# A change to a kernel

A Trainium2 kernel in raw Bass. Each change is traced through the code before it is run; then its result is given, and at the end why.

## The inputs

The reference program's inputs, by name, type and shape:

~~~text
x: float32 [64, 128, 128]
ctx_1024: float32 [64, 77, 128]
L0_attn_w_in: float32 [128, 128]
L0_attn_b_in: float32 [128]
L0_attn_conv_w: float32 [128, 128, 3]
L0_attn_conv_b: float32 [128]
L0_attn_A_log: float32 [128, 16]
L0_attn_D: float32 [128]
L0_attn_w_B: float32 [16, 128]
L0_attn_b_B: float32 [16]
L0_attn_w_C: float32 [16, 128]
L0_attn_b_C: float32 [16]
L0_attn_w_d1: float32 [8, 128]
L0_attn_b_d1: float32 [8]
L0_attn_w_d2: float32 [128, 8]
L0_attn_b_d2: float32 [128]
L0_attn_w_out: float32 [128, 128]
L0_attn_b_out: float32 [128]
L0_xattn_Wq: float32 [1024, 128]
L0_xattn_bq: float32 [1024]
L0_xattn_Wkv: float32 [2048, 128]
L0_xattn_bkv: float32 [2048]
L0_xattn_Wo: float32 [128, 1024]
L0_xattn_bo: float32 [128]
L0_ffn_w1: float32 [128, 512]
L0_ffn_b1: float32 [512]
L0_ffn_w2: float32 [512, 128]
L0_ffn_b2: float32 [128]
L1_attn_g1: float32 [128]
L1_attn_Wq: float32 [1024, 128]
L1_attn_Wkv: float32 [128, 128]
L1_attn_Wout: float32 [128, 1024]
L1_attn_g2: float32 [128]
L1_xattn_Wq: float32 [128, 128]
L1_xattn_bq: float32 [128]
L1_xattn_Wk: float32 [128, 128]
L1_xattn_bk: float32 [128]
L1_xattn_Wv: float32 [128, 128]
L1_xattn_bv: float32 [128]
L1_ffn_w1_w: float32 [512, 128]
L1_ffn_w1_s: float32 [512]
L1_ffn_w2_w: float32 [512, 128]
L1_ffn_w2_s: float32 [512]
L1_ffn_h1_w: float32 [512, 512]
L1_ffn_h1_s: float32 [512]
L1_ffn_h2_w: float32 [512, 512]
L1_ffn_h2_s: float32 [512]
L1_ffn_w3_w: float32 [128, 512]
L1_ffn_w3_s: float32 [128]
~~~

## The kernel

This version passes the check below. Parts that the changes do not touch are left out, as marked.

~~~python
from contextlib import ExitStack
import numpy as np
import concourse.bass as bass
from concourse import mybir
F32 = mybir.dt.float32
BF16 = mybir.dt.bfloat16
I32 = mybir.dt.int32
ALU = mybir.AluOpType
ACT = mybir.ActivationFunctionType
AX = mybir.AxisListType.X
BATCH, SEQ, C, CTX = 64, 128, 128, 77
TOK, CTOK = BATCH * SEQ, BATCH * CTX
EPS = 1e-5
STATES, RANK = 16, 8
HEADS, DH = 16, 64
PAIRS = HEADS // 2
FF = 512
FC = FF // 128
# ... lines 19 to 23 left out
    def step(self, name):
        assert self.steps[self.turn] == name, (self.steps[self.turn], name)
        self.turn = (self.turn + 1) % len(self.steps)
        return self.sem, 1
    def at(self, name, r):
        return self.sem, len(self.steps) * r + self.steps.index(name) + 1
def begun(r):
    return not isinstance(r, int) or r >= 0
def at_columns(eng, first, n):
    return bass.ds(first if isinstance(first, int) else eng.snap(first), n)
def wait_all(eng, *marks):
    marks = [(sem, v if isinstance(v, int) else eng.snap(v)) for sem, v in marks]
    for sem, v in marks:
        eng.wait_ge(sem, v)
# ... lines 38 to 48 left out
    NB = 4
    G = BATCH // NB
    N = NB * SEQ
# ... lines 52 to 56 left out
        def sb(name, shape, dt=F32):
            return ctx.enter_context(nc.sbuf_tensor("a_" + name, shape, dt))
        def ps(name, shape=(128, 512), dt=F32):
            return ctx.enter_context(nc.psum_tensor("a_" + name, list(shape), dt))
        def tr(name, steps):
            return Track(nc, ctx, "a_" + name, steps)
        xf = sb("xf", [128, 2, N])
        xt = sb("xt", [128, 2, N])
        xo = sb("xo", [128, 2, N])
# ... lines 66 to 68 left out
        f3 = sb("f3", [128, N])
# ... lines 70 to 85 left out
        t1 = sb("t1", [128, N])
        t2 = sb("t2", [128, N])
        t3 = sb("t3", [128, N])
        decay = [ps("decay0"), ps("decay1")]
        pc = [ps("pc0"), ps("pc1")]
        py = ps("py")
# ... lines 92 to 95 left out
        load_t = ctx.enter_context(nc.semaphore("a_load_t"))
        store = ctx.enter_context(nc.semaphore("a_store"))
# ... lines 98 to 101 left out
        vf = tr("vf", "sum sub ssum csum csub cssum clip")
        sf = tr("sf", "sq lnv rstd h conv csq clnv crstd e1 ln1 sg1 e2 ln2 sg2 bc hi absz ez lz relu mid")
        pef = tr("pef", "mean var h conv bc z")
# ... lines 105 to 187 left out
                def step(g, p, front, main, tail):
                    q = 1 - p
                    for k in range(SLOTS):
                        if main:
                            r = SLOTS * g + k
                            if k == 0:
                                pool.wait_ge(*gf.at("u", g))
                            pool.wait_ge(spread[k % 4], 16 * (4 * g + k // 4 + 1))
                            if begun(r - 4):
                                pool.wait_ge(*vs.at("scan", r - 4))
                            gp.tensor_tensor(bx[:, k % 4, :], bcopy[:, k % 4, :], drive_u[:, p, :],
                                             ALU.mult).then_inc(*bxt.step("bx"))
                        if tail and k == 4:
                            pool.wait_ge(*vt.at("y", g - 1))
                            gp.tensor_tensor(t1[:], t1[:], gate[:, q, :], ALU.mult).then_inc(*gt.step("gated"))
                        lead(front_pool, g, p, k, front)
# ... lines 204 to 217 left out
                def step(g, p, front, main, tail):
                    q = 1 - p
                    for k in range(SLOTS):
                        if u := unit(g, p, k, 1, main, tail):
                            gu, pu, j, r = u
                            if j == 0:
                                pe.wait_ge(*gf.at("lo", gu))
                            if begun(r - 2):
                                pe.wait_ge(*vs.at("prod", r - 2))
                            mm(pc[j % 2][:], S["sel"][:, STATES + j, :], bc3[:, pu, :], start=True, stop=True
                               ).then_inc(*pec.step("c"))
                        sum_y(g, p, k, main, tail)
                        if tail:
                            tail_pe(k, g - 1, q)
                        lead(front_pe, g, p, k, front)
# ... lines 233 to 408 left out
                        V.tensor_reduce(small[:, 0, :], b4(xf[:, q, :]), AX, ALU.add).then_inc(*vf.step("sum"))
# ... lines 410 to 466 left out
        def ps(name):
            return ctx.enter_context(nc.psum_tensor("p_" + name, [128, 512], F32))
        pwo = [ps("wo0"), ps("wo1")]
        pao = [ps("ao0"), ps("ao1")]
        pf3 = ps("f3")
# ... lines 472 to 475 left out
        made = Track(nc, ctx, "p_made", "wo ao xv at0 at1 yb0 yb1 f3")
# ... lines 477 to 517 left out
                V.tensor_scalar(cs3[:], S["center"], W["s3"], None, ALU.mult).then_inc(*vmade.step("cs3"))
# ... lines 519 to 537 left out
                V.tensor_copy(S["c_bo"], pxv[:, 128:130]).then_inc(*vmade.step("xv"))
# ... lines 539 to 548 left out
                V.tensor_copy(W["f3"], pf3[:]).then_inc(*vmade.step("f3"))
                dve.wait_ge(*vmade.at("f3", 0))
def cross_phase(nc, S, W):
    NB = 2
    G = BATCH // NB
    N = NB * SEQ
# ... lines 555 to 561 left out
        def sb(name, shape, dt=F32):
            return ctx.enter_context(nc.sbuf_tensor("b_" + name, shape, dt))
        def ps(name, width=512):
            return ctx.enter_context(nc.psum_tensor("b_" + name, [128, width], F32))
        def tr(name, steps):
            return Track(nc, ctx, "b_" + name, steps)
        xf = sb("xf", [128, 2, N])
        cf = sb("cf", [128, 2, NC])
        xt = sb("xt", [128, 2, N])
        xo = sb("xo", [128, 2, N])
        xs = sb("xs", [128, 2, N])
        ones = sb("ones", [128, N])
        yy = sb("yy", [128, 2, NB, HEADS, CTX])
        vv = sb("vv", [CTX, 2, NB, HEADS * DH])
# ... lines 576 to 579 left out
        pn = sb("pn", [128, 2, 2 * UW])
        pt_sb = sb("pt_sb", [CTX, 2, QH * SEQ])
        attn = sb("attn", [128, 2, PAIRS, N])
        t1 = sb("t1", [128, N])
        t2 = sb("t2", [128, N])
        t3 = sb("t3", [128, N])
        pscore = ps("pscore", 1024)
        ptr = [ps("ptr0"), ps("ptr1")]
        pattn = ps("pattn")
        py = ps("py")
# ... lines 590 to 593 left out
        load_t = ctx.enter_context(nc.semaphore("b_load_t"))
        store = ctx.enter_context(nc.semaphore("b_store"))
# ... lines 596 to 603 left out
        pea = tr("pea", "a")
# ... lines 605 to 610 left out
        peo = tr("peo", "out var")
        so = tr("so", "sq ln rstd")
        vo = tr("vo", "sum out")
# ... lines 614 to 659 left out
                def step(g, p, front, main, tail):
                    q = 1 - p
                    for d in range(SLOTS):
                        if u := unit(g, p, d, 0, main, tail):
                            _, _, j, r = u
                            pool.wait_ge(*vsum.at("inv", r))
                            if begun(r - 2):
                                pool.wait_ge(*pet.at("t", r - 2))
                            gp.tensor_tensor(heads(pn[:, j % 2, :]), heads(e[:, j % 2, :]), over(inv[:, j % 2, :], CTX),
                                             ALU.mult).then_inc(*pnt.step("n"))
                        if front and d == 1:
                            pool.wait_ge(load, 16 * g + 32)
                            if begun(g - 1):
                                pool.wait_ge(*pes.at("s", SLOTS * g - 1))
                            gp.tensor_tensor(xs[:, q, :], xf[:, q, :], ones[:], ALU.add).then_inc(*xst.step("x"))
# ... lines 675 to 829 left out
                            V.scalar_tensor_tensor(out=t1[:], in0=pout[:, 0:N], scalar=S["c_bo"][:, 0:1], in1=xt[:, q, :],
                                                   op0=ALU.add, op1=ALU.add).then_inc(*vo.step("sum"))
# ... lines 832 to 845 left out
    NB = 4
    G = BATCH // NB
    N = NB * SEQ
# ... lines 849 to 852 left out
        def sb(name, shape, dt=F32):
            return ctx.enter_context(nc.sbuf_tensor("c_" + name, shape, dt))
        def ps(name):
            return ctx.enter_context(nc.psum_tensor("c_" + name, [128, 512], F32))
        def tr(name, steps):
            return Track(nc, ctx, "c_" + name, steps)
        xf = sb("xf", [128, 2, N])
        xt = sb("xt", [128, 2, N])
        xo = sb("xo", [128, 2, N])
# ... lines 862 to 870 left out
        t1 = sb("t1", [128, N])
        t2 = sb("t2", [128, N])
        t3 = sb("t3", [128, N])
        ph = [ps("ph0"), ps("ph1")]
        po = [ps("po0"), ps("po1")]
# ... lines 876 to 879 left out
        load_t = ctx.enter_context(nc.semaphore("c_load_t"))
        store = ctx.enter_context(nc.semaphore("c_store"))
# ... lines 882 to 890 left out
        so = tr("so", "sq ln rstd")
        vo = tr("vo", "out")
        vobround = tr("vobround", "o")
        vsum = tr("vsum", "s")
        peo = tr("peo", "center var")
# ... lines 896 to 1061 left out
def causal_phase(nc, S, W):
    NB = 2
    G = BATCH // NB
    N = NB * SEQ
    SLOTS = 8
    UNITS = SLOTS // 2
    QP = PAIRS // 2
# ... lines 1069 to 1071 left out
    with ExitStack() as ctx:
        def sb(name, shape, dt=F32):
            return ctx.enter_context(nc.sbuf_tensor("d_" + name, shape, dt))
        def ps(name, width=512):
            return ctx.enter_context(nc.psum_tensor("d_" + name, [128, width], F32))
        def tr(name, steps):
            return Track(nc, ctx, "d_" + name, steps)
        xf = sb("xf", [128, 2, N])
        xt = sb("xt", [128, 2, N])
        xo = sb("xo", [128, 2, N])
        xn = sb("xn", [128, N])
        u2 = sb("u2", [128, N])
        u3 = sb("u3", [128, N])
        sq = sb("sq", [128, 2, 2 * N])
# ... lines 1086 to 1093 stand in the diff
        den = sb("den", [128, QP * SEQ])
        attn = sb("attn", [128, 2, PAIRS, N])
        t1 = sb("t1", [128, N])
# ... lines 1097 to 1104 stand in the diff
        load = ctx.enter_context(nc.semaphore("d_load"))
        load_t = ctx.enter_context(nc.semaphore("d_load_t"))
        store = ctx.enter_context(nc.semaphore("d_store"))
        made = tr("made", "ones shift full keep")
        pef = tr("pef", "var v")
        sf = tr("sf", "sq ln rstd")
        vf = tr("vf", "xn v")
        pep = tr("pep", "p")
        pen = tr("pen", "n")
        sqt = tr("sqt", "sq")
        vmx = tr("vmx", "max")
        spt = tr("spt", "ln rstd")
        vpt = tr("vpt", "unit")
# ... lines 1118 to 1124 stand in the diff
        so = tr("so", "sq ln rstd sq2 ln2 rstd2")
        vo = tr("vo", "norm sum out")
        QUERY = {2: (1, 0), 3: (1, 1), 5: (1, 2), 7: (1, 3), 1: (0, 4)}
        LENGTH = {3: (1, 0), 4: (1, 1), 6: (1, 2), 0: (0, 3), 2: (0, 4)}
        UNIT = {4: (1, 0), 5: (1, 1), 7: (1, 2), 1: (0, 3), 3: (0, 4)}
        def piece(table, g, p, k, front, main):
            ahead, i = table.get(k, (0, -1))
            if i < 0 or not (front if ahead else main):
                return None
            gu, pu = (g + 1, 1 - p) if ahead else (g, p)
            return gu, pu, i, PIECES * gu + i, (pu + i) % 2
        def scored(g, k, main):
            return (k // 2, UNITS * g + k // 2) if main and k % 2 == 0 else None
        def summed(g, p, k, main, tail):
            if k % 2 == 0:
                return None
            if k == 1:
                return (g - 1, 1 - p, UNITS - 1, UNITS * g - 1) if tail else None
            return (g, p, (k - 3) // 2, UNITS * g + (k - 3) // 2) if main else None
        with nc.Block() as block:
            @block.sync
            def _(sp):
                def step(g, p, front, main, tail):
# ... lines 1148 to 1164 left out
                    if tail:
                        back = at_columns(sp, (g - 1) * N, N)
                        sp.wait_ge(*vo.at("out", g - 1))
                        sp.dma_start(xres[:, back], xo[:, q, :]).then_inc(store, 16)
                sp.dma_start(xf[:, 0, :], xres[:, 0:N]).then_inc(load, 16)
                drive(sp, G, step)
                sp.wait_ge(store, 16 * G)
# ... lines 1172 to 1178 stand in the diff
                gp.affine_select(out=keep[:], in_=keep[:], pattern=[[1, SEQ]], compare_op=ALU.is_ge, fill=0.0, base=0,
                                 channel_multiplier=-1).then_inc(*made.step("keep"))
                pool.wait_ge(*made.at("keep", 0))
                def step(g, p, front, main, tail):
                    for j in range(UNITS):
                        if main:
                            r = UNITS * g + j
                            for odd in range(2):
                                pool.wait_ge(*ext.at(f"e{odd}", r))
                                half = pr[:, j % 2, odd, :].rearrange("p (i t) -> p i t", i=QP)
                                gp.tensor_tensor(half, half, keep[:].unsqueeze(1).to_broadcast([128, QP, SEQ]), ALU.mult
                                                 ).then_inc(*gmt.step(f"m{odd}"))
                drive(pool, G, step)
            @block.tensor
            def _(pe):
                mm = nc.tensor.matmul
                pe.wait_ge(*made.at("shift", 0))
                def scores(g, p, j, r):
# ... lines 1197 to 1200 left out
                    for odd in range(2):
                        half = slice(64 * odd, 64 * odd + 64)
# ... lines 1203 to 1206 left out
                def weighted(g, p, j, r):
                    b = j % 2
                    pe.wait_ge(*gmt.at("m1", r))
                    if begun(r - 1):
# ... lines 1211 to 1221 stand in the diff
                    if i == 0:
                        op = mm(pq[bank][:, 0:N], W["ak"], xn[:], start=True, stop=True)
                    else:
                        for j in range(2):
                            c = 2 * (i - 1) + j
                            op = mm(pq[bank][:, N * j:N * (j + 1)], W["aq"][:, 128 * c:128 * (c + 1)], xn[:],
                                    start=True, stop=True)
                    op.then_inc(*pep.step("p"))
                def lengths(gu, pu, i, r, bank):
                    pe.wait_ge(*sqt.at("sq", r))
                    if i == 0:
                        pe.wait_ge(*vf.at("v", gu))
                    else:
                        pe.wait_ge(*vmx.at("max", r - 1))
                    w = N if i == 0 else 2 * N
                    mm(pn[:, 0:w], S["pair"], sq[:, bank, 0:w], start=True, stop=True).then_inc(*pen.step("n"))
                def output(g, q, first):
                    for i in range(first, first + QP):
                        op = mm(pm[:, 0:N], W["ao"][:, 128 * i:128 * (i + 1)], attn[:, q, i, :],
                                start=i == 0, stop=i == PAIRS - 1, skip_group_check=True)
                    op.then_inc(*peo.step("out0" if first == 0 else "out1"))
                def step(g, p, front, main, tail):
                    q = 1 - p
                    for k in range(SLOTS):
                        if u := scored(g, k, main):
# ... lines 1247 to 1280 stand in the diff
                               ).then_inc(*peo.step("var"))
                        if tail and k == 5:
                            pe.wait_ge(*vo.at("sum", g - 1))
                            mm(pm[:, 0:N], S["center"], t1[:], start=True, stop=True, skip_group_check=True
# ... lines 1285 to 1291 left out
            def _(act):
# ... lines 1293 to 1295 left out
                def squares(gu, pu, i, r, bank):
                    w = N if i == 0 else 2 * N
                    act.wait_ge(*pep.at("p", r))
                    if begun(r - 2):
                        act.wait_ge(*pen.at("n", r - 2))
                    A(sq[:, bank, 0:w], pq[bank][:, 0:w], ACT.Square).then_inc(*sqt.step("sq"))
                def roots(gu, pu, i, r, bank):
# ... lines 1303 to 1307 left out
                    A(s, s, ACT.Exp, scale=-0.5, bias=shift[:]).then_inc(*spt.step("rstd"))
                def step(g, p, front, main, tail):
                    q = 1 - p
                    for k in range(SLOTS):
# ... lines 1312 to 1319 stand in the diff
                                act.wait_ge(*pef.at("var", g))
                            A(u2[:], xf[:, q, :], ACT.Square).then_inc(*sf.step("sq"))
                        if front and k == 1:
                            act.wait_ge(*pef.at("var", g + 1))
# ... lines 1324 to 1326 left out
                        if tail and k == 3:
                            act.wait_ge(*peo.at("out1", g - 1))
                            A(t2[:], pm[:, 0:N], ACT.Square).then_inc(*so.step("sq"))
                        if u := scored(g, k, main):
# ... lines 1331 to 1346 stand in the diff
                            if u := piece(UNIT, g, p, k, front, main):
                                roots(*u)
                        if tail and k == 4:
                            act.wait_ge(*peo.at("var", g - 1))
                            A(t3[:], pm[:, N:2 * N], ACT.Ln, bias=S["eps"]).then_inc(*so.step("ln"))
                            act.wait_ge(*so.at("ln", g - 1))
# ... lines 1353 to 1363 left out
            def _(dve):
                V = nc.vector
                SC = V.scalar_tensor_tensor
# ... lines 1367 to 1372 stand in the diff
                            if i == 0:
                                V.tensor_tensor(kn[:, pu, :], pq[bank][:, 0:N], ln[:, bank, 0:N],
                                                ALU.mult).then_inc(*vpt.step("unit"))
# ... lines 1376 to 1378 left out
                        if front and k == 2:
# ... lines 1380 to 1382 left out
                            SC(out=xn[:], in0=xf[:, q, :], scalar=W["g1"], in1=u3[:], op0=ALU.mult, op1=ALU.mult
                               ).then_inc(*vf.step("xn"))
# ... lines 1385 to 1392 stand in the diff
                            w = N if i == 0 else 2 * N
                            low = 1e-24 if i == 0 else 1e-24 / 256
                            dve.wait_ge(*pen.at("n", r))
                            V.tensor_scalar(ln[:, bank, 0:w], pn[:, 0:w], low, None, ALU.max
                                            ).then_inc(*vmx.step("max"))
                        if u := summed(g, p, k, main, tail):
# ... lines 1399 to 1408 stand in the diff
                               ).then_inc(*vo.step("norm"))
# ... lines 1410 to 1420 stand in the diff
    G = BATCH // NB
    N = NB * SEQ
    NC = NB * CTX
    xres = S["x"]
    with ExitStack() as ctx:
        def sb(name, shape, dt=F32):
            return ctx.enter_context(nc.sbuf_tensor("e_" + name, shape, dt))
        def ps(name):
            return ctx.enter_context(nc.psum_tensor("e_" + name, [128, 512], F32))
        def tr(name, steps):
            return Track(nc, ctx, "e_" + name, steps)
        xf = sb("xf", [128, 2, N])
        cf = sb("cf", [128, 2, NC])
        xt = sb("xt", [128, 2, N])
        xo = sb("xo", [128, 2, N])
        qt = sb("qt", [128, 2, N])
        kt = sb("kt", [128, 2, NC])
        vv = sb("vv", [CTX, 3 * 2, NB * 128])
        e = sb("e", [128, NC])
# ... lines 1440 to 1445 stand in the diff
        pk = ps("pk")
# ... lines 1447 to 1449 left out
        po = ps("po")
# ... lines 1451 to 1453 left out
        load_t = ctx.enter_context(nc.semaphore("e_load_t"))
        store = ctx.enter_context(nc.semaphore("e_store"))
        pef = tr("pef", "q k v")
        sf = tr("sf", "q k")
        vf = tr("vf", "v")
        pem = tr("pem", "s t")
        vm = tr("vm", "max sub sum inv")
        sm = tr("sm", "e p")
# ... lines 1462 to 1468 stand in the diff
            return ap.unsqueeze(2).to_broadcast([128, NB, CTX])
        with nc.Block() as block:
            @block.sync
            def _(sp):
                def step(g, p, front, main, tail):
                    q = 1 - p
# ... lines 1475 to 1481 stand in the diff
                        ahead_c = at_columns(sp, (g + 2) * NC, NC)
                        if begun(g):
                            wait_all(sp, (load, 16 * g + 32), (load_c, 16 * g + 32), pef.at("v", g))
# ... lines 1485 to 1497 left out
            def _(pe):
                mm = nc.tensor.matmul
                def step(g, p, front, main, tail):
                    q = 1 - p
                    if main:
# ... lines 1503 to 1505 left out
                        for b in range(NB):
                            op = mm(psc[:, CTX * b:CTX * (b + 1)], qt[:, p, SEQ * b:SEQ * (b + 1)],
# ... lines 1508 to 1521 stand in the diff
                        pe.wait_ge(load_c, 16 * g + 32)
                        if begun(g):
                            pe.wait_ge(*sf.at("k", g))
                            pe.wait_ge(*vf.at("v", g))
# ... lines 1526 to 1543 left out
                def step(g, p, front, main, tail):
                    if main:
                        pool.wait_ge(*vm.at("inv", g))
                        if begun(g - 1):
                            pool.wait_ge(*pem.at("t", g - 1))
                        nc.gpsimd.tensor_tensor(heads(pn[:]), heads(e[:]), over(small[:, 2, :]), ALU.mult
                                                ).then_inc(*gm.step("n"))
                drive(pool, G, step)
            @block.scalar
            def _(act):
                A = nc.scalar.activation
                nc.scalar.preload_act_table_set("natural_log_exp_and_others")
# ... lines 1556 to 1563 stand in the diff
                    if front:
                        act.wait_ge(*pef.at("q", g + 1))
                        A(qt[:, q, :], pq[:], ACT.Identity, bias=W["xbq"]).then_inc(*sf.step("q"))
# ... lines 1567 to 1577 left out
            @block.vector
            def _(dve):
# ... lines 1580 to 1585 stand in the diff
                        V.tensor_reduce(small[:, 0, :], scores, AX, ALU.max).then_inc(*vm.step("max"))
                        dve.wait_ge(*vm.at("max", g))
# ... lines 1588 to 1591 left out
                        V.tensor_reduce(small[:, 1, :], heads(e[:]), AX, ALU.add).then_inc(*vm.step("sum"))
                        dve.wait_ge(*vm.at("sum", g))
                        V.reciprocal(small[:, 2, :], small[:, 1, :]).then_inc(*vm.step("inv"))
                    if front:
                        dve.wait_ge(*pef.at("v", g + 1))
                        V.tensor_copy(vv[:, q, :], pvl[0:CTX, :]).then_inc(*vf.step("v"))
                    if tail:
# ... lines 1599 to 1606 stand in the diff
    G = BATCH // NB
    N = NB * SEQ
    SLOTS = 2 * FC
    xres = S["x"]
    with ExitStack() as ctx:
        def sb(name, shape, dt=F32):
            return ctx.enter_context(nc.sbuf_tensor("f_" + name, shape, dt))
        def ps(name):
            return ctx.enter_context(nc.psum_tensor("f_" + name, [128, 512], F32))
        def tr(name, steps):
            return Track(nc, ctx, "f_" + name, steps)
        xf = sb("xf", [128, 2, N])
        xt = sb("xt", [128, 2, N])
        xo = sb("xo", [128, 2, N])
        th = sb("th", [128, N])
# ... lines 1622 to 1627 stand in the diff
        ph = [ps("ph0"), ps("ph1")]
        po = ps("po")
# ... lines 1630 to 1633 left out
        load_t = ctx.enter_context(nc.semaphore("f_load_t"))
        store = ctx.enter_context(nc.semaphore("f_store"))
        pef = tr("pef", "ab")
        sf = tr("sf", "tanh")
        vf = tr("vf", "half prod")
        pem = tr("pem", "h")
# ... lines 1640 to 1646 stand in the diff
                def step(g, p, front, main, tail):
# ... lines 1648 to 1654 left out
                        sp.dma_start(xf[:, q, :], xres[:, ahead]).then_inc(load, 16)
# ... lines 1656 to 1662 stand in the diff
                        sp.wait_ge(*vo.at("out", g - 1))
                        sp.dma_start(S["out"][:, back], xo[:, q, :]).then_inc(store, 16)
# ... lines 1665 to 1667 left out
            def _(pe):
                mm = nc.tensor.matmul
                def step(g, p, front, main, tail):
                    q = 1 - p
                    for k in range(SLOTS):
# ... lines 1673 to 1682 left out
                        if main:
# ... lines 1684 to 1693 left out
                                op = mm(ph[k % 2][:], w[:, i, 128 * c:128 * (c + 1)], src, start=i == 0, stop=i == FC - 1)
# ... lines 1695 to 1706 stand in the diff
                            mm(pv[:], S["mean"], t2[:], start=True, stop=True).then_inc(*peo.step("var"))
                drive(pe, G, step)
            @block.scalar
            def _(act):
                A = nc.scalar.activation
                nc.scalar.preload_act_table_set("gelu_and_others")
                def step(g, p, front, main, tail):
                    for k in range(SLOTS):
# ... lines 1715 to 1719 left out
                        if main:
# ... lines 1721 to 1723 left out
                            if k == FC and begun(g - 1):
                                act.wait_ge(*peo.at("out", g - 1))
# ... lines 1726 to 1733 stand in the diff
                            A(t3[:], pv[:], ACT.Ln, bias=S["eps"]).then_inc(*so.step("ln"))
                            act.wait_ge(*so.at("ln", g - 1))
                            A(t3[:], t3[:], ACT.Exp, scale=-0.5).then_inc(*so.step("rstd"))
# ... lines 1737 to 1739 left out
            def _(dve):
                V = nc.vector
                def step(g, p, front, main, tail):
                    q = 1 - p
                    for k in range(SLOTS):
                        if front and k >= FC:
# ... lines 1746 to 1750 left out
                            V.scalar_tensor_tensor(out=th[:], in0=th[:], scalar=1.0, in1=pab[0][:],
                                                   op0=ALU.add, op1=ALU.mult).then_inc(*vf.step("half"))
# ... lines 1753 to 1763 stand in the diff
    with ExitStack() as ctx:
        eye = ctx.enter_context(nc.sbuf_tensor("s_eye", [96, 32], F32))
# ... lines 1766 to 1768 left out
        wo = ctx.enter_context(nc.sbuf_tensor("s_wo", [128, 128], F32))
        pd = ctx.enter_context(nc.psum_tensor("s_pd", [128, 512], F32))
        po = ctx.enter_context(nc.psum_tensor("s_po", [128, 512], F32))
        loaded = ctx.enter_context(nc.semaphore("s_loaded"))
        made = Track(nc, ctx, "s_made", "p")
        vmade = Track(nc, ctx, "s_vmade", "sel eps bz neg wd cw cb")
        amade = Track(nc, ctx, "s_amade", "a")
        W = S["W"]
# ... lines 1777 to 1792 left out
                nc.tensor.matmul(po[:, 0:128], wo[:], S["center"][:], start=True, stop=True)
                nc.tensor.matmul(po[:, 128:129], S["center"][:], W["b_out"], start=True, stop=True
                                 ).then_inc(*made.step("p"))
# ... lines 1796 to 1815 left out
WB = {"wq": 1024, "wk": 1024, "bq": PAIRS, "bk": PAIRS, "wv": 1024, "bv": PAIRS, "wo": 1024, "bo": 1,
# ... lines 1817 to 1826 left out
    at, out = 0, {}
# ... lines 1828 to 1834 left out
        def sb(name, shape, dt=F32):
            return ctx.enter_context(nc.sbuf_tensor(name, shape, dt))
        S, W = {}, {}
# ... lines 1838 to 1911 left out
    center = one - f(1 / 128)
# ... lines 1913 to 1920 left out
    given, A = {}, {}
# ... lines 1922 to 1924 left out
        A[name] = nc.dram_tensor("in_" + name, a.shape, _mybir.dt.from_np(a.dtype), kind="ExternalInput").ap()
# ... lines 1926 to 1929 left out
~~~

## The check

Each version is built for the chip and then run in the instruction-level simulator with its race detector on. The run must end, and the outputs must be finite and agree with the reference within bounds. A version can fail by a data race, a semaphore race, a deadlock, NaN or inf, wrong values, a read of memory that it has not written, or a refusal by the build. The simulator fills memory that was never written with NaN and refuses most reads of bytes that still belong to an earlier tile.

## Change 1, to the kernel above

~~~diff
--- before.py
+++ after.py
@@ -1086,8 +1086,7 @@
         ln = sb("ln", [128, 2, 2 * N])
         kn = sb("kn", [128, 2, N])
         qn = sb("qn", [128, 2, PAIRS, N])
-        vv = sb("vv", [128, 2, NB, DH])
-        ones = sb("ones", [128, DH])
+        vv = sb("vv", [128, 2, NB, 3, DH])
         keep = sb("keep", [128, SEQ])
         shift = sb("shift", [128, 1])
         pr = sb("pr", [128, 2, 2, QP * SEQ])
@@ -1097,8 +1096,7 @@
         t2 = sb("t2", [128, N])
         t3 = sb("t3", [128, N])
         pscore = ps("pscore", 1024)
-        pattn = ps("pattn")
-        pden = ps("pden")
+        pattn = ps("pattn", 1024)
         pq = [ps("pq0"), ps("pq1")]
         pn = ps("pn")
         pm = ps("pm")
@@ -1118,7 +1116,7 @@
         pes = tr("pes", "s")
         ext = tr("ext", "e0 e1")
         gmt = tr("gmt", "m0 m1")
-        pea = tr("pea", "a")
+        pea = tr("pea", "a0 a1")
         sdt = tr("sdt", "ln inv")
         vat = tr("vat", "n")
         peo = tr("peo", "out0 out1 var center var2")
@@ -1172,7 +1170,7 @@
             @block.gpsimd
             def _(pool):
                 gp = nc.gpsimd
-                gp.memset(ones[:], 1.0).then_inc(*made.step("ones"))
+                gp.memset(vv[:], 1.0).then_inc(*made.step("ones"))
                 gp.memset(shift[:], 0.5 * SHIFT * float(np.log(2.0))).then_inc(*made.step("shift"))
                 gp.memset(keep[:], 1.0).then_inc(*made.step("full"))
                 pool.wait_ge(*made.at("full", 0))
@@ -1211,11 +1209,10 @@
                         pe.wait_ge(*vat.at("n", r - 1))
                     if j == 0:
                         pe.wait_ge(*vf.at("v", g))
-                    for bank, w in ((pattn, vv[:, p, b, :]), (pden, ones[:])):
-                        for odd in range(2):
-                            op = mm(bank[64 * odd:64 * odd + 64, :], w, pr[:, j % 2, odd, :], start=True, stop=True,
-                                    skip_group_check=True)
-                    op.then_inc(*pea.step("a"))
+                    for odd in range(2):
+                        w = vv[:, p, b, 1 - odd:3 - odd, :].rearrange("p i d -> p (i d)")
+                        mm(pattn[:, 512 * odd:512 * (odd + 1)], w, pr[:, j % 2, odd, :], start=True, stop=True
+                           ).then_inc(*pea.step(f"a{odd}"))
                 def project(gu, pu, i, r, bank):
                     if begun(r - 2):
                         pe.wait_ge(*vpt.at("unit", r - 2))
@@ -1247,34 +1244,38 @@
                             scores(g, p, *u)
                         if u := summed(g, p, k, main, tail):
                             weighted(*u)
-                        if u := piece(LENGTH, g, p, k, front, main):
-                            lengths(*u)
-                        if front and k == 0:
-                            pe.wait_ge(*sf.at("sq", g + 1))
-                            if begun(g - 2):
-                                pe.wait_ge(*vo.at("out", g - 2))
-                            mm(pm[:, N:2 * N], S["mean"], u2[:], start=True, stop=True).then_inc(*pef.step("var"))
-                        if tail and k == 2:
-                            pe.wait_ge(*vat.at("n", UNITS * g - 1))
-                            output(g, q, QP)
-                        if front and k == 2:
-                            pe.wait_ge(*vf.at("xn", g + 1))
-                        if u := piece(QUERY, g, p, k, front, main):
-                            project(*u)
-                        if tail and k == 1:
-                            pe.wait_ge(*vat.at("n", UNITS * (g - 1) + 1))
-                            if front:
-                                pe.wait_ge(*sf.at("ln", g + 1))
-                            if begun(g - 2):
-                                pe.wait_ge(*vo.at("out", g - 2))
-                            output(g, q, 0)
-                        if front and k == 2:
+                        if front and k == 3:
                             if begun(g):
                                 pe.wait_ge(*vmx.at("max", PIECES * (g + 1) - 1))
                             for b in range(NB):
                                 op = mm(pn[:, DH * b:DH * (b + 1)], xn[:, SEQ * b:SEQ * (b + 1)], W["av"],
                                         start=True, stop=True, skip_group_check=True)
                             op.then_inc(*pef.step("v"))
+                        if k != 3:
+                            if u := piece(LENGTH, g, p, k, front, main):
+                                lengths(*u)
+                        if front and k == 0:
+                            pe.wait_ge(*sf.at("sq", g + 1))
+                            if begun(g - 1):
+                                pe.wait_ge(*vo.at("out", g - 1))
+                            mm(pm[:, N:2 * N], S["mean"], u2[:], start=True, stop=True).then_inc(*pef.step("var"))
+                        if tail and k == 2:
+                            pe.wait_ge(*vat.at("n", UNITS * g - 1))
+                            if front:
+                                pe.wait_ge(*sf.at("ln", g + 1))
+                            output(g, q, QP)
+                        if front and k == 2:
+                            pe.wait_ge(*vf.at("xn", g + 1))
+                        if u := piece(QUERY, g, p, k, front, main):
+                            project(*u)
+                        if k == 3:
+                            if u := piece(LENGTH, g, p, k, front, main):
+                                lengths(*u)
+                        if main and k == 7:
+                            pe.wait_ge(*vat.at("n", UNITS * g + 1))
+                            if begun(g - 1):
+                                pe.wait_ge(*vo.at("out", g - 1))
+                            output(g, p, 0)
                         if tail and k == 4:
                             pe.wait_ge(*so.at("sq", g - 1))
                             mm(pm[:, N:2 * N], S["mean"], t2[:], start=True, stop=True, skip_group_check=True
@@ -1312,8 +1313,9 @@
                         if k != 4:
                             if u := piece(UNIT, g, p, k, front, main):
                                 roots(*u)
-                        if u := piece(LENGTH, g, p, k, front, main):
-                            squares(*u)
+                        if k == 3:
+                            if u := piece(LENGTH, g, p, k, front, main):
+                                squares(*u)
                         if front and k == 0:
                             act.wait_ge(load, 16 * g + 32)
                             if begun(g):
@@ -1331,16 +1333,24 @@
                             j, r = u
                             act.wait_ge(*pes.at("s", r))
                             if begun(r - 2):
-                                act.wait_ge(*pea.at("a", r - 2))
+                                act.wait_ge(*pea.at("a1", r - 2))
                             for odd in range(2):
                                 A(pr[:, j % 2, odd, :], pscore[:, 512 * odd:512 * (odd + 1)], ACT.Exp, scale=16.0
                                   ).then_inc(*ext.step(f"e{odd}"))
-                        if u := summed(g, p, k, main, tail):
-                            _, _, j, r = u
-                            act.wait_ge(*pea.at("a", r))
+                        done = summed(g, p, k, main, tail)
+                        if done:
+                            _, _, j, r = done
                             if begun(r - 1):
                                 act.wait_ge(*vat.at("n", r - 1))
-                            A(den[:], pden[:], ACT.Ln).then_inc(*sdt.step("ln"))
+                            for odd in range(2):
+                                act.wait_ge(*pea.at(f"a{odd}", r))
+                                op = A(den[64 * odd:64 * odd + 64, :],
+                                       pattn[64 - 64 * odd:128 - 64 * odd, 512 * odd:512 * (odd + 1)], ACT.Ln)
+                            op.then_inc(*sdt.step("ln"))
+                        if k % 2:
+                            if u := piece(QUERY, g, p, k, front, main):
+                                squares(*u)
+                        if done:
                             act.wait_ge(*sdt.at("ln", r))
                             A(den[:], den[:], ACT.Exp, scale=-1.0).then_inc(*sdt.step("inv"))
                         if k == 4:
@@ -1367,6 +1377,11 @@
                 def step(g, p, front, main, tail):
                     q = 1 - p
                     for k in range(SLOTS):
+                        if tail and k == 7:
+                            dve.wait_ge(*so.at("rstd2", g - 1))
+                            if begun(g - 2):
+                                dve.wait_ge(store, 16 * g - 16)
+                            V.tensor_tensor(xo[:, q, :], pm[:, 0:N], t3[:], ALU.mult).then_inc(*vo.step("out"))
                         if u := piece(UNIT, g, p, k, front, main):
                             gu, pu, i, r, bank = u
                             dve.wait_ge(*spt.at("rstd", r))
@@ -1385,8 +1400,8 @@
                         if front and k == 3:
                             dve.wait_ge(*pef.at("v", g + 1))
                             if begun(g - 1):
-                                dve.wait_ge(*pea.at("a", UNITS * g - 1))
-                            V.tensor_copy(vv[:, q, :, :], pn[:, 0:NB * DH].rearrange("p (b d) -> p b d", b=NB)
+                                dve.wait_ge(*pea.at("a1", UNITS * g - 1))
+                            V.tensor_copy(vv[:, q, :, 1, :], pn[:, 0:NB * DH].rearrange("p (b d) -> p b d", b=NB)
                                           ).then_inc(*vf.step("v"))
                         if u := piece(LENGTH, g, p, k, front, main):
                             gu, pu, i, r, bank = u
@@ -1399,10 +1414,13 @@
                             gu, pu, j, r = u
                             hh, b = j // 2, j % 2
                             dve.wait_ge(*sdt.at("inv", r))
-                            V.tensor_tensor(attn[:, pu, QP * hh:QP * (hh + 1), SEQ * b:SEQ * (b + 1)],
-                                            pattn[:].rearrange("p (i t) -> p i t", i=QP),
-                                            den[:].rearrange("p (i t) -> p i t", i=QP), ALU.mult
-                                            ).then_inc(*vat.step("n"))
+                            for odd in range(2):
+                                half = slice(64 * odd, 64 * odd + 64)
+                                op = V.tensor_tensor(
+                                    attn[half, pu, QP * hh:QP * (hh + 1), SEQ * b:SEQ * (b + 1)],
+                                    pattn[half, 512 * odd:512 * (odd + 1)].rearrange("p (i t) -> p i t", i=QP),
+                                    den[half, :].rearrange("p (i t) -> p i t", i=QP), ALU.mult)
+                            op.then_inc(*vat.step("n"))
                         if tail and k == 4:
                             dve.wait_ge(*so.at("rstd", g - 1))
                             SC(out=t1[:], in0=pm[:, 0:N], scalar=W["g2"], in1=t3[:], op0=ALU.mult, op1=ALU.mult
@@ -1410,11 +1428,6 @@
                             dve.wait_ge(*vo.at("norm", g - 1))
                             dve.wait_ge(load_t, 16 * g)
                             V.tensor_tensor(t1[:], t1[:], xt[:, q, :], ALU.add).then_inc(*vo.step("sum"))
-                        if tail and k == 7:
-                            dve.wait_ge(*so.at("rstd2", g - 1))
-                            if begun(g - 2):
-                                dve.wait_ge(store, 16 * g - 16)
-                            V.tensor_tensor(xo[:, q, :], pm[:, 0:N], t3[:], ALU.mult).then_inc(*vo.step("out"))
                 drive(dve, G, step)
 def single_phase(nc, S, W):
     NB = 4
@@ -1440,6 +1453,7 @@
         pn = sb("pn", [128, NC])
         pt_sb = sb("pt_sb", [CTX, 2, N])
         small = sb("small", [128, 3, NB])
+        t1 = sb("t1", [128, N])
         t2 = sb("t2", [128, N])
         t3 = sb("t3", [128, N])
         pq = ps("pq")
@@ -1462,7 +1476,7 @@
         gm = tr("gm", "n")
         peo = tr("peo", "out var")
         so = tr("so", "sq ln rstd")
-        vo = tr("vo", "out")
+        vo = tr("vo", "sum out")
         def heads(ap):
             return ap.rearrange("p (b k) -> p b k", b=NB)
         def over(ap):
@@ -1475,7 +1489,11 @@
                     if main:
                         here = at_columns(sp, g * N, N)
                         if begun(g - 1):
-                            sp.wait_ge(*peo.at("out", g - 1))
+                            if begun(g - 2):
+                                both = [(load_t, 16 * g), vo.at("sum", g - 2)]
+                                wait_all(sp, *(both if p == 0 else reversed(both)))
+                            else:
+                                sp.wait_ge(load_t, 16 * g)
                         sp.dma_start(xt[:, p, :], xres[:, here]).then_inc(load_t, 16)
                     if front and not (isinstance(g, int) and g + 2 >= G):
                         ahead = at_columns(sp, (g + 2) * N, N)
@@ -1508,14 +1526,12 @@
                                     kt[:, p, CTX * b:CTX * (b + 1)], start=True, stop=True)
                         op.then_inc(*pem.step("s"))
                     if tail:
-                        pe.wait_ge(load_t, 16 * g)
                         pe.wait_ge(*sm.at("p", g - 1))
                         if begun(g - 2):
-                            pe.wait_ge(*vo.at("out", g - 2))
-                        mm(po[:], S["center"], xt[:, q, :], start=True, stop=False, skip_group_check=True)
+                            pe.wait_ge(*vo.at("sum", g - 2))
                         for b in range(NB):
                             op = mm(po[:, SEQ * b:SEQ * (b + 1)], vv[:, q, 128 * b:128 * (b + 1)],
-                                    pt_sb[:, q, SEQ * b:SEQ * (b + 1)], start=False, stop=True, skip_group_check=True)
+                                    pt_sb[:, q, SEQ * b:SEQ * (b + 1)], start=True, stop=True)
                         op.then_inc(*peo.step("out"))
                     if front:
                         pe.wait_ge(load, 16 * g + 32)
@@ -1556,8 +1572,8 @@
                 def step(g, p, front, main, tail):
                     q = 1 - p
                     if tail:
-                        act.wait_ge(*peo.at("out", g - 1))
-                        A(t2[:], po[:], ACT.Square, bias=S["c_bo"][:, 1:2]).then_inc(*so.step("sq"))
+                        act.wait_ge(*vo.at("sum", g - 1))
+                        A(t2[:], t1[:], ACT.Square).then_inc(*so.step("sq"))
                     if main:
                         act.wait_ge(*vm.at("sub", g))
                         A(e[:], e[:], ACT.Exp, scale=C ** -0.5).then_inc(*sm.step("e"))
@@ -1580,6 +1596,13 @@
                 V = nc.vector
                 def step(g, p, front, main, tail):
                     q = 1 - p
+                    if tail:
+                        dve.wait_ge(*peo.at("out", g - 1))
+                        dve.wait_ge(load_t, 16 * g)
+                        if begun(g - 2):
+                            dve.wait_ge(*vo.at("out", g - 2))
+                        V.scalar_tensor_tensor(out=t1[:], in0=po[:], scalar=S["c_bo"][:, 1:2], in1=xt[:, q, :],
+                                               op0=ALU.add, op1=ALU.add).then_inc(*vo.step("sum"))
                     if main:
                         dve.wait_ge(*pem.at("s", g))
                         scores = heads(psc[:, 0:NC])
@@ -1599,8 +1622,7 @@
                         dve.wait_ge(*so.at("rstd", g - 1))
                         if begun(g - 2):
                             dve.wait_ge(store, 16 * g - 16)
-                        V.scalar_tensor_tensor(out=xo[:, q, :], in0=po[:], scalar=S["c_bo"][:, 1:2], in1=t3[:],
-                                               op0=ALU.add, op1=ALU.mult).then_inc(*vo.step("out"))
+                        V.tensor_tensor(xo[:, q, :], t1[:], t3[:], ALU.mult).then_inc(*vo.step("out"))
                 drive(dve, G, step)
 def ffn_phase(nc, S, W):
     NB = 4
@@ -1622,6 +1644,7 @@
         ha = sb("ha", [128, 2, FC, N])
         hb = sb("hb", [128, FC, N])
         hc = sb("hc", [128, FC, N])
+        t1 = sb("t1", [128, N])
         t2 = sb("t2", [128, N])
         t3 = sb("t3", [128, N])
         pab = [ps("pa"), ps("pb")]
@@ -1640,7 +1663,7 @@
         sm = tr("sm", "gelu")
         peo = tr("peo", "out var")
         so = tr("so", "sq ln rstd")
-        vo = tr("vo", "out")
+        vo = tr("vo", "sum out")
         with nc.Block() as block:
             @block.sync
             def _(sp):
@@ -1656,7 +1679,11 @@
                     if main:
                         here = at_columns(sp, g * N, N)
                         if begun(g - 1):
-                            sp.wait_ge(*peo.at("out", g - 1))
+                            if begun(g - 2):
+                                both = [(load_t, 16 * g), vo.at("sum", g - 2)]
+                                wait_all(sp, *(both if p == 0 else reversed(both)))
+                            else:
+                                sp.wait_ge(load_t, 16 * g)
                         sp.dma_start(xt[:, p, :], xres[:, here]).then_inc(load_t, 16)
                     if tail:
                         back = at_columns(sp, (g - 1) * N, N)
@@ -1695,12 +1722,10 @@
                             op.then_inc(*pem.step("h"))
                         if tail and k == 0:
                             pe.wait_ge(*sm.at("gelu", SLOTS * g - 1))
-                            pe.wait_ge(load_t, 16 * g)
                             if begun(g - 2):
-                                pe.wait_ge(*vo.at("out", g - 2))
-                            mm(po[:], S["center"], xt[:, q, :], start=True, stop=False)
+                                pe.wait_ge(*vo.at("sum", g - 2))
                             for i in range(FC):
-                                op = mm(po[:], W["f3"][:, 128 * i:128 * (i + 1)], hc[:, i, :], start=False, stop=i == FC - 1)
+                                op = mm(po[:], W["f3"][:, 128 * i:128 * (i + 1)], hc[:, i, :], start=i == 0, stop=i == FC - 1)
                             op.then_inc(*peo.step("out"))
                         if tail and k == 1:
                             pe.wait_ge(*so.at("sq", g - 1))
@@ -1726,8 +1751,8 @@
                             dst, scale = (hb, W["t1"]) if k < FC else (hc, W["t2"])
                             A(dst[:, c, :], ph[k % 2][:], ACT.Gelu, scale=scale[:, c:c + 1]).then_inc(*sm.step("gelu"))
                         if tail and k == 0:
-                            act.wait_ge(*peo.at("out", g - 1))
-                            A(t2[:], po[:], ACT.Square).then_inc(*so.step("sq"))
+                            act.wait_ge(*vo.at("sum", g - 1))
+                            A(t2[:], t1[:], ACT.Square).then_inc(*so.step("sq"))
                         if tail and k == 2:
                             nc.scalar.preload_act_table_set("natural_log_exp_and_others")
                             act.wait_ge(*peo.at("var", g - 1))
@@ -1753,11 +1778,17 @@
                             dve.wait_ge(*vf.at("half", r))
                             V.scalar_tensor_tensor(out=ha[:, q, c, :], in0=th[:], scalar=W["s2"][:, c:c + 1],
                                                    in1=pab[1][:], op0=ALU.mult, op1=ALU.mult).then_inc(*vf.step("prod"))
+                        if tail and k == 0:
+                            dve.wait_ge(*peo.at("out", g - 1))
+                            dve.wait_ge(load_t, 16 * g)
+                            if begun(g - 2):
+                                dve.wait_ge(*vo.at("out", g - 2))
+                            V.tensor_tensor(t1[:], po[:], xt[:, q, :], ALU.add).then_inc(*vo.step("sum"))
                         if tail and k == 3:
                             dve.wait_ge(*so.at("rstd", g - 1))
                             if begun(g - 2):
                                 dve.wait_ge(store, 16 * g - 16)
-                            V.tensor_tensor(xo[:, q, :], po[:], t3[:], ALU.mult).then_inc(*vo.step("out"))
+                            V.tensor_tensor(xo[:, q, :], t1[:], t3[:], ALU.mult).then_inc(*vo.step("out"))
                 drive(dve, G, step)
 PHASES = [ssm_phase, prepare_phase, cross_phase, gelu_phase, causal_phase, single_phase, ffn_phase]
 def setup_phase(nc, S, A, L):
~~~

### Trace

Step 1. Hunks, in order.
- Causal buffers: `vv` becomes `[128, 2, NB, 3, DH]`; `ones` goes.
- Causal PSUM: `pattn` is 1024 wide; `pden` goes.
- `pea` gains steps "a0 a1".
- Pool memsets all of `vv` under step "ones".
- `weighted` issues two matmuls, one per bank of `pattn`.
- PE `step`: the v matmul moves to k == 3, LENGTH at k == 3 moves later, the var wait goes from `vo.at("out", g - 2)` to `g - 1`, `output(..., 0)` moves from tail k == 1 to main k == 7, and a `sf` "ln" wait moves to k == 2.
- ACT: `squares` moves to QUERY at odd k, with LENGTH kept for k == 3; `den` is read crosswise from `pattn`.
- DVE: "out" moves to the head of k == 7; the `vv` copy goes to slot 1; the attn multiply is split.
- Single and ffn: new `t1`, new `vo` step "sum", the centre matmul of `xt` goes, and the xt load waits change.

Step 2. Does the causal PSUM fit? `pscore` 2 banks, `pattn` 2, `pq` 2, `pn` 1, `pm` 1: 8 banks of 2 KiB. `pden` paid for the widening. `vv` grows from 1 KiB to 3 KiB per partition and `ones` gives back 256 bytes, a small growth.

Step 3. Are the stationary slices right? For odd = 0, `1 - odd:3 - odd` is slots 1:3, v then ones; partitions 0-63 hold the numerator and 64-127 the sum. For odd = 1, slots 0:2, ones then v, swap the halves. ACT reads `pattn[64 - 64 * odd:128 - 64 * odd, ...]`: rows 64-127 of bank 0 into `den[0:64]`, then rows 0-63 of bank 1 into `den[64:128]`. DVE multiplies numerator and `den` of the same half. The layout agrees, and the `tensor_tensor` has only one PSUM input.

Step 4. Who fills the ones slots first? `gp.memset(vv[:], 1.0)` is step 1 of `made`; PE opens with `pe.wait_ge(*made.at("shift", 0))`, value 2, which takes both memsets. DVE's copy into slot 1 waits for `pef.at("v", g + 1)`, which PE raises after that wait. Write after write is thus ordered through PE.

Step 5. Is `pattn` safe between engines? ACT waits for `pea.at(f"a{odd}", r)`, values 2r+1 and 2r+2. PE's next unit waits for `vat.at("n", r - 1)`, which DVE raises on its second multiply, after `sdt` "inv". While ACT reads bank 0, PE may only be in bank 1. Closed by that `vat` wait.

Step 6. Do the `squares` pieces still come in order? Piece 0 comes at k == 3 from LENGTH; pieces 1, 2 and 3 from QUERY at k = 3, 5, 7; piece 4 at k = 1 of the next step. That is 0, 1, 2, 3, 4 once each, and PE projects at k = 2, 3, 5, 7, 1. The order matches `pep`.

Step 7. Is the new `pm` wait satisfiable? PE at k == 0 reads:
`if begun(g - 1):` / `pe.wait_ge(*vo.at("out", g - 1))`.
In step g, `tail` handles group g-1 and `front` group g+1, as `output(g, q, QP)` at tail with `vat.at("n", UNITS * g - 1)` and `sf.at("sq", g + 1)` show. The only increment of "out" stands in DVE under `if tail and k == 7:`, so out of group g-1 is made in step g itself.

Run it. In step 0, `begun(-1)` is false, so PE goes on and at k == 7 issues `output(0, p, 0)`, making `peo` 1. In step 1, front holds, `begun(0)` is true, and PE at k == 0 waits for `vo` at 3*0+2+1 = 3.
- `vo` 3 needs DVE's k == 7, which waits for `so.at("rstd2", 0)` and, earlier on the same queue, for `so.at("rstd", 0)` before "norm" at k == 4.
- `so` "sq" of group 0 is ACT's tail k == 3: `act.wait_ge(*peo.at("out1", g - 1))`, with value 2.
- `peo` 2 comes from `output(g, q, QP)` on PE at tail k == 2 of step 1, behind the k == 0 wait on PE's own queue.

PE therefore waits on DVE, DVE on ACT and ACT on PE. The removed line asked for group g-2, whose "out" is made in step g-1; the new one asks for a value two slots before PE gives its own contribution to it.

Step 8. Could some other order break the cycle? The wait is on PE's instruction stream and the increment that feeds it is a later PE matmul. PE's queue pulls only weight loads ahead of matmuls, per the Trainium skill's TensorE page; matmuls stay in program order. Could the body of `drive`, left out, shift g? The load wait `16 * g + 32` in front and `store, 16 * g - 16` in tail fix the same numbering, and any register-valued g makes `begun` true. The cycle stands on every schedule.

Step 9. Would `pm` be right without it? `output(g, p, 0)` at k == 7 opens the accumulation in `pm[:, 0:N]`. The var matmul at k == 0 of the next step writes `pm[:, N:2 * N]` of the same bank with `start=True`, and the Trainium skill's PSUM page says that such a first matmul clears the written bits of the whole bank over its quadrants. The matmuls for i = 4 to 7 at k == 2 have `start=False`, so they would overwrite the sum of pairs 0 to 3. In the earlier order both halves came at k == 1 and 2 with no start between. This is a second fault, a wrong value, reached only past the wait in step 7.

Step 10. Single and ffn. The xt slot p of group g was last read by "sum" of g-2, and sp waits for `vo.at("sum", g - 2)` and `load_t` at 16*g. PE's overwrite of `po` waits for "sum" of g-2, its only reader. `t1` is rewritten after `vo.at("out", g - 2)`, and that "out" follows "rstd", which follows ACT's read of `t1`. In ffn, PE's k == 0 tail needs "sum" of g-2, made one step earlier, so no such cycle arises. Dropping the centre matmul needs xt already centred; causal's `mm(pm[:, 0:N], S["center"], t1[:], ...)` gives single a centred input. How the unprinted weights are centred cannot be seen.

Step 11. Weighing. The cycle in step 7 is certain and is met in step 1 of the causal phase, at k == 0, before the cleared bits of step 9 could yield a wrong sum at k == 2. None of the operands examined looks illegal for its engine. The forecast is a hang: PE stays at the wait for `vo` 3 while ACT waits for `peo` 2.

Verdict before the run: it deadlocks (chance of passing: 3 in 100).

### Result

The version deadlocked.

~~~text
DeadlockException: Deadlock detected!
simulate(): machine quiescent with 19 timeline(s) still parked — deadlock:
  core 0 I-8014: parked on SemWait { wait: SyncWait { sync_type: semaphore, id: 190, ant_name: Some("d_vo"), wait_mode: sem_ge_imm, wait_value: Some(3), wait_reg: None }, receive_overhead_ns: 0 }
  core 0 I-8150: parked on SemWait { wait: SyncWait { sync_type: semaphore, id: 183, ant_name: Some("d_ext"), wait_mode: sem_ge_imm, wait_value: Some(11), wait_reg: None }, receive_overhead_ns: 35 }
  core 0 I-8400: parked on SemWait { wait: SyncWait { sync_type: semaphore, id: 190, ant_name: Some("d_vo"), wait_mode: sem_ge_imm, wait_value: Some(3), wait_reg: None }, receive_overhead_ns: 29 }
  core 0 I-9078: parked on SemWait { wait: SyncWait { sync_type: semaphore, id: 173, ant_name: Some("d_pef"), wait_mode: sem_ge_imm, wait_value: Some(5), wait_reg: None }, receive_overhead_ns: 8 }
[cut]
~~~

## Trying a fix

Step 7: `d_vo` 3 is its wait for `out` of group 0; `d_pef` 5 is ACT at k == 1, earlier than the `peo` 2 predicted. The list is cut. The repair waits for g - 2 and, for step 9, keeps the written bits.

~~~diff
--- before.py
+++ after.py
@@ -1257,7 +1257,8 @@
                         if front and k == 0:
                             pe.wait_ge(*sf.at("sq", g + 1))
-                            if begun(g - 1):
-                                pe.wait_ge(*vo.at("out", g - 1))
-                            mm(pm[:, N:2 * N], S["mean"], u2[:], start=True, stop=True).then_inc(*pef.step("var"))
+                            if begun(g - 2):
+                                pe.wait_ge(*vo.at("out", g - 2))
+                            mm(pm[:, N:2 * N], S["mean"], u2[:], start=not begun(g - 1), stop=True, skip_group_check=True
+                               ).then_inc(*pef.step("var"))
                         if tail and k == 2:
                             pe.wait_ge(*vat.at("n", UNITS * g - 1))
~~~

`out` of g - 2 is made in step g - 1, so the cycle opens. From g = 1, `output` at k == 7 has cleared the bank's bits; the mean then overwrites clear columns and leaves the open sum alone. Earlier steps keep `start=True`. The main risk is this reliance on whole-bank clearing; the single and ffn phases also run for the first time. A pass is likely. Chance of passing: 80 in 100.

The patched version passed the check.

The pass bears out that the cycle is gone and that the outputs agree with the reference; the patched version was not run on a chip. The patch cures both faults and keeps `output(g, p, 0)` at k == 7, giving up only the tightened wait. From g = 2 the restored wait is already met by PE's k == 7 wait of the step before. The wait and the `start` flag were not tested apart.

## Why change 1 failed

A wait must not need a value whose producer needs later work from the same queue; the rule comes from the code and the message. Before the change the wait, under `begun(g - 2)`, asked for a value made one step earlier. The Trainium skill's page on debugging hangs lists an unsatisfiable set of semaphore waits as a cause; matmuls keep program order, so a chip would hang too (not run).

The trace in hindsight. Step 7 decided it, and its chain through `peo` is a real dependency. Step 11 is false in "ACT waits for `peo` 2": ACT stops two slots earlier, at `pef` 5, which the var matmul right behind PE's blocked wait would raise, and asks for `peo` 2 only at k == 3.

Step 9's second fault stands in the printed code, but no run met it alone.

Step 10's doubt over centring rested on left-out lines; the passing run, which keeps that part of the change, settles it for the simulator. Step 8 argued past the left-out `drive`; the parked values agree.

To carry over. When a software-pipelined step's wait is tightened to a later group, find the slot that makes that value and check that its chain needs nothing queued behind the wait on the same engine. When part of a PSUM accumulation moves to another slot, check for a `start=True` into the same bank and quadrants in between.
